# A change to a kernel

A Trainium2 kernel in Tile for eight cores. Each change is traced through the code before it is run; then its result is given, and at the end why.

## The inputs

From the reference program:

~~~python
kernel_name = 'mk_adj_preln_d2_adj_r2_cf1188'
~~~

The reference program's inputs, by name, type and shape, before any split over the cores:

~~~text
x: bfloat16 [2048, 512]
adj: bfloat16 [2048, 2048]
L1_gnn_W: bfloat16 [8, 512, 64]
L1_gnn_a1: bfloat16 [8, 64]
L1_gnn_a2: bfloat16 [8, 64]
L1_gnn_W1: bfloat16 [256, 512]
L1_gnn_b1: bfloat16 [256]
L1_gnn_W2: bfloat16 [128, 256]
L1_gnn_b2: bfloat16 [128]
L1_gnn_W3: bfloat16 [256, 128]
L1_gnn_b3: bfloat16 [256]
L1_gnn_W4: bfloat16 [512, 256]
L1_gnn_b4: bfloat16 [512]
~~~

## The kernel

This version passes the check below.

~~~python
import contextlib
from concourse.libnrt import PhysicalAddress, get_dma_mask_from_physical, logical_to_physical_core_id
from concourse import mybir
import concourse.bass as bass
BF = mybir.dt.bfloat16
F32 = mybir.dt.float32
ALU = mybir.AluOpType
AF = mybir.ActivationFunctionType
AX = mybir.AxisListType
GROUPS = [list(range(8))]
SPLIT = [(9, 13, 7)] * 3 + [(8, 12, 6)] * 3 + [(9, 12, 6)] * 2
KA, KB, KC = 8, 13, 12
I32 = mybir.dt.int32
BIG = 1e30
LIMIT = 60.0
NWARM = 11
def input_shard_spec():
    return {}
def kernel(tc, ins, outs):
    nc = tc.nc
    V, A, P, T = nc.vector, nc.scalar, nc.gpsimd, nc.tensor
    x, adj = ins["x"], ins["adj"]
    out = outs[0]
    A.preload_act_table_set("natural_log_exp_and_others")
    def gather(dst, src, i):
        inc = cc.remote_dma_broadcast_einops(dst, src, remote_sem=cc.sems[i], repeat="R p f -> S p R f")
        cc.wait_inc(cc.sems[i], inc, acquire=[dst])
    with contextlib.ExitStack() as es:
        sb = es.enter_context(tc.sbuf_pool(name="sb", bufs=1))
        pt = es.enter_context(tc.psum_pool(name="pt", bufs=2))
        pm = es.enter_context(tc.psum_pool(name="pm", bufs=3))
        pa = es.enter_context(tc.psum_pool(name="pa", bufs=3))
        ident = sb.tile([128, 128], BF, name="ident")
        onesf = sb.tile([128, 128], BF, name="onesf")
        P.memset(onesf[:], 1.0)
        P.affine_select(ident[:], onesf[:], pattern=[[-1, 128]], compare_op=ALU.is_equal, fill=0.0,
                        base=0, channel_multiplier=1)
        stat = sb.tile([128, 8, 4], F32, name="stat")
        zf0 = sb.tile([128, 4096], BF, name="zf0")
        zf1 = sb.tile([128, 4096], BF, name="zf1")
        zf1c = [zf1[:, c * 2048:(c + 1) * 2048].rearrange("p (r f) -> p r f", r=8) for c in range(2)]
        zf0c = [zf0[:, c * 2048:(c + 1) * 2048].rearrange("p (r f) -> p r f", r=8) for c in range(2)]
        dall = sb.tile([128, 8, 16], F32, name="dall")
        wst = [sb.tile([128, 8, 3, 2, 66], BF, name=f"wst{j}") for j in range(4)]
        cl = sb.tile([128, 8, 128], BF, name="cl")
        P.memset(cl[:], 0.0)
        P.memset(cl[0:16], 1.0)
        fin = [zf0[:].rearrange("p (r f) -> p r f", r=8), zf1[:].rearrange("p (r f) -> p r f", r=8)]
        cc = es.enter_context(tc.collective(replica_groups=GROUPS, sems=13,
                                            shared_outs=[stat[:], zf0[:], zf1[:], dall[:], cl[:], *(w[:] for w in wst)]))
        ET = mybir.EngineType
        es.enter_context(tc.manual_schedule(engines={ET.PE, ET.Activation, ET.DVE, ET.Pool}))
        zeros = sb.tile([128, 512], BF, name="zeros")
        V.memset(zeros[:], 0.0)
        brow = sb.tile([128, 2, 2, 128], BF, name="brow")
        P.memset(brow[:], 0.0)
        epst = sb.tile([128, 1], F32, name="epst")
        V.memset(epst[:], 1e-5)
        rr = sb.tile([128, 8, 256], BF, name="rr")
        V.memset(rr[:], 0.0)
        V.tensor_scalar(rr[0:8], ident[0:8, 0:8].unsqueeze(2).to_broadcast([8, 8, 256]), -1.0, None, op0=ALU.mult)
        sel = sb.tile([16, 8], BF, name="sel")
        P.tensor_tensor(sel[:], ident[0:16, 8:16], ident[0:16, 0:8], op=ALU.subtract)
        rsel = sb.tile([128, 4, 128], BF, name="rsel")
        P.memset(rsel[:], 0.0)
        P.tensor_copy(rsel[0:16], ident[0:16, 8:12].unsqueeze(2).to_broadcast([16, 4, 128]))
        r16 = sb.tile([128, 256], BF, name="r16")
        P.memset(r16[:], 0.0)
        sgn = sb.tile([16, 2], F32, name="sgn")
        P.memset(sgn[:, 0:1], -0.8)
        P.memset(sgn[0:8, 0:1], 0.0)
        identf = sb.tile([128, 128], F32, name="identf")
        P.tensor_copy(identf[:], ident[:])
        rd_ = nc.dram_tensor("rd_", (4, 256), BF)
        l0_cm = tc.sbuf_pool(name="l0", bufs=1)
        l0 = l0_cm.__enter__()
        row0 = nc.sync.partition_id() * 256
        arow = l0.tile([128, 2, 2048], BF, name="arow")
        acol = l0.tile([128, 16, 256], BF, name="acol")
        xo = sb.tile([128, 2, 512], BF, name="xo")
        xf = l0.tile([128, 16, 512], BF, name="xf")
        nc.sync.dma_start(out=xo[:], in_=x[bass.ds(row0, 256), :].rearrange("(t p) f -> p t f", p=128))
        for q in range(4):
            nc.sync.dma_start(out=arow[:, :, q * 512:(q + 1) * 512],
                              in_=adj[bass.ds(row0, 256), q * 512:(q + 1) * 512].rearrange("(t p) m -> p t m", p=128))
        for q in range(4):
            nc.sync.dma_start(out=acol[:, q * 4:(q + 1) * 4, :],
                              in_=adj[q * 512:(q + 1) * 512, bass.ds(row0, 256)].rearrange("(k p) n -> p k n", p=128))
        def load_x(lo, hi):
            nc.sync.dma_start(out=xf[:, lo:hi, :], in_=x[lo * 128:hi * 128, :].rearrange("(k p) f -> p k f", p=128))
        load_x(0, 4)
        load_x(4, 7)
        heat = pa.tile([128, 512], F32, name="heat", tag="acc")
        def warm(n):
            for _ in range(n):
                T.matmul(heat[:], lhsT=zeros[:, 0:128], rhs=zeros[:], start=True, stop=True, skip_group_check=True)
        warm(8)
        st = sb.tile([128, 2, 6], F32, name="st")
        mv = sb.tile([128, 2, 2], F32, name="mv")
        for t in range(2):
            V.bn_stats(st[:, t, :], xo[:, t, :])
            V.bn_aggr(mv[:, t, :], st[:, t, :])
        vare = sb.tile([128, 2], F32, name="vare")
        nmean = sb.tile([128, 2], F32, name="nmean")
        V.tensor_scalar(vare[:], mv[:, :, 1], 1e-5, None, op0=ALU.add)
        sqv = sb.tile([128, 2], F32, name="sqv")
        V.tensor_scalar(nmean[:], mv[:, :, 0], -1.0, None, op0=ALU.mult)
        rsum = sb.tile([128, 2, 5], F32, name="rsum")
        V.memset(rsum[:, :, 4:5], 1.0)
        junk = l0.tile([128, 2, 512], BF, name="junk")
        at = sb.tile([128, 16, 256], BF, name="at")
        sp = l0.tile([128, 16, 256], BF, name="sp")
        rs = sb.tile([128, 2], F32, name="rs")
        tps = []
        degp = pm.tile([128, 2], F32, name="degp", tag="mm")
        T.matmul(degp[:], lhsT=zeros[:, 0:128], rhs=zeros[:, 0:2], start=True, stop=False, skip_group_check=True)
        def sum_cols(q):
            for k in range(q * 4, q * 4 + 4):
                for t in range(2):
                    T.matmul(degp[:, t:t + 1], lhsT=acol[:, k, t * 128:(t + 1) * 128], rhs=onesf[:, 0:1], start=False,
                             stop=k == 15, skip_group_check=True)
        def sum_rows(q):
            A.activation(junk[:, 0, :], arow[:, 0, q * 512:(q + 1) * 512], AF.Copy, scale=0.5, accum_out=rsum[:, 0, q:q + 1])
            V.tensor_scalar(junk[:, 1, :], arow[:, 1, q * 512:(q + 1) * 512], 0.5, 0.0, op0=ALU.mult, op1=ALU.add,
                            accum_out=rsum[:, 1, q:q + 1])
        def turn(q):
            tps.append(pt.tile([128, 4, 256], BF, name="tp", tag="tp"))
            for kk in range(4):
                for t in range(2):
                    k = q * 4 + kk
                    T.transpose(tps[q][:, kk, t * 128:(t + 1) * 128], arow[:, t, k * 128:(k + 1) * 128], ident[:])
        def keep(eng, q):
            (eng.copy if eng is A else eng.tensor_copy)(at[:, q * 4:(q + 1) * 4, :], tps[q][:])
        def add_s(q):
            V.tensor_tensor(sp[:, q * 4:(q + 1) * 4, :], at[:, q * 4:(q + 1) * 4, :], acol[:, q * 4:(q + 1) * 4, :], op=ALU.add)
        sum_rows(0)
        turn(0)
        keep(A, 0)
        sum_rows(1)
        turn(1)
        keep(V, 1)
        sum_rows(2)
        sum_rows(3)
        turn(2)
        turn(3)
        for q in range(4):
            sum_cols(q)
        keep(A, 2)
        keep(V, 3)
        V.tensor_reduce(rs[:], rsum[:], axis=AX.X, op=ALU.add)
        A.activation(sqv[:], vare[:], AF.Ln)
        A.activation(sqv[:], sqv[:], AF.Exp, scale=0.5)
        add_s(0)
        add_s(1)
        warm(NWARM)
        deg = sb.tile([128, 2], F32, name="deg")
        qq_ = sb.tile([128, 2], F32, name="qq_")
        pay = sb.tile([128, 2, 2], F32, name="pay")
        dinv = sb.tile([128, 2], F32, name="dinv")
        dhal = sb.tile([128, 2], F32, name="dhal")
        V.scalar_tensor_tensor(deg[:], degp[:], 0.5, rs[:], op0=ALU.mult, op1=ALU.add)
        V.scalar_tensor_tensor(qq_[:], deg[:], 1e-30, vare[:], op0=ALU.max, op1=ALU.mult)
        add_s(2)
        A.activation(qq_[:], qq_[:], AF.Ln)
        A.activation(qq_[:], qq_[:], AF.Exp, scale=-0.5)
        V.scalar_tensor_tensor(pay[:, :, 0], deg[:], 0.0, qq_[:], op0=ALU.is_gt, op1=ALU.mult)
        V.tensor_mul(pay[:, :, 1], nmean[:], pay[:, :, 0])
        gather(stat[:], pay[:].rearrange("p t c -> p (t c)"), 0)
        for k in (7, 10, 13):
            V.tensor_copy(xf[:, k, 0:1], pay[:, 0, 0:1])
        add_s(3)
        load_x(7, 10)
        load_x(10, 13)
        load_x(13, 16)
        wsb = sb.tile([128, 4, 8, 64], BF, name="wsb")
        ab = sb.tile([128, 2, 512], BF, name="ab")
        w1 = sb.tile([128, 2, 512], BF, name="w1")
        w2 = sb.tile([128, 256], BF, name="w2")
        w3 = sb.tile([128, 2, 128], BF, name="w3")
        w4 = sb.tile([128, 4, 256], BF, name="w4")
        bb = sb.tile([128, 1], BF, name="bb")
        b4 = sb.tile([128, 512], BF, name="b4")
        for tl in (wsb[:, 0, 0, 0:1], wsb[:, 1, 0, 0:1], wsb[:, 2, 0, 0:1], wsb[:, 3, 0, 0:1], ab[:, 0, 0:1], ab[:, 1, 0:1],
                   w2[:, 0:1], w3[:, 0, 0:1]):
            P.tensor_copy(tl, pay[:, 0, 0:1])
        for i in range(2):
            nc.sync.dma_start(out=ab[:, i, :], in_=ins[f"L1_gnn_a{i + 1}"][:, :].flatten().partition_broadcast(128))
        for kt in range(4):
            nc.sync.dma_start(out=wsb[:, kt], in_=ins["L1_gnn_W"][:, kt * 128:(kt + 1) * 128, :].rearrange("h p d -> p h d"))
        nc.sync.dma_start(out=w2[:], in_=ins["L1_gnn_W2"][:, :])
        nc.sync.dma_start(out=w3[:], in_=ins["L1_gnn_W3"][:, :].rearrange("(t p) f -> p t f", p=128))
        go = l0.tile([128, 2, 512], BF, name="go")
        V.tensor_mul(dinv[:], sqv[:], pay[:, :, 0])
        V.tensor_scalar(dhal[:], dinv[:], 0.5, None, op0=ALU.mult)
        for t in range(2):
            P.tensor_scalar(go[:, t, :], xo[:, t, :], pay[:, t, 0:1], pay[:, t, 1:2], op0=ALU.mult, op1=ALU.add)
            P.tensor_scalar(go[:, t, :], go[:, t, :], 0.0, dinv[:, t:t + 1], op0=ALU.max, op1=ALU.mult)
        g = l0.tile([128, 16, 512], BF, name="g")
        for k in range(16):
            sc, bi = stat[:, k // 2, (k % 2) * 2:(k % 2) * 2 + 1], stat[:, k // 2, (k % 2) * 2 + 1:(k % 2) * 2 + 2]
            if k in (1, 3, 6, 8, 10, 12, 14):
                A.activation(g[:, k, :], xf[:, k, :], AF.Relu, bias=bi, scale=sc)
                continue
            eng = V
            eng.tensor_scalar(g[:, k, :], xf[:, k, :], sc, bi, op0=ALU.mult, op1=ALU.add)
            if k in (0, 2, 15):
                eng.tensor_scalar(g[:, k, :], g[:, k, :], 0.0, None, op0=ALU.max)
            elif k in (5, 9, 13):
                two = g[:, 4:6, :] if k == 5 else g[:, k - 2:k + 1:2, :]
                V.tensor_scalar(two, two, 0.0, None, op0=ALU.max)
        wa = sb.tile([128, 4, 2, 8], BF, name="wa")
        wt = l0.tile([128, 4, 2, 8, 64], BF, name="wt")
        waf = sb.tile([128, 4, 2, 8], F32, name="waf")
        def mul_wa(eng, i, c):
            eng.tensor_tensor(wt[:, c, i], wsb[:, c], ab[:, i, :].rearrange("p (h d) -> p h d", h=8), op=ALU.mult)
        def sum_wa(i, c):
            V.tensor_reduce(waf[:, c, i, :], wt[:, c, i], axis=AX.X, op=ALU.add)
        mask = sb.tile([128, 16, 256], BF, name="mask")
        mbias = sb.tile([128, 16 - KC, 256], BF, name="mbias")
        flip = sb.tile([128, KB - KA, 256], mybir.dt.uint16, name="flip")
        atg = at[:].rearrange("p (r t) n -> p t r n", t=2)
        zo = [l0.tile([128, 512], BF, name=f"zo{t}") for t in range(2)]
        zps = [pm.tile([128, 512], F32, name="zp", tag="mm") for t in range(2)]
        for t, k in [(t, k) for k in range(7) for t in range(2)] + [(t, k) for t in range(2) for k in range(7, 16)]:
            T.matmul(zps[t][:], lhsT=sp[:, k, t * 128:(t + 1) * 128], rhs=g[:, k, :], start=k == 0, stop=k == 15)
        mul_wa(P, 0, 0)
        for t in range(2):
            for c in range(2):
                cs = slice(c * 256, c * 256 + 256)
                V.scalar_tensor_tensor(zo[t][:, cs], zps[t][:, cs], dhal[:, t:t + 1], go[:, t, cs], op0=ALU.mult, op1=ALU.add)
                gather((zf1c if t else zf0c)[c], zo[t][:, cs], ((1, 10), (2, 12))[t][c])
            if t == 0:
                for c in range(1, 3):
                    mul_wa(P, 0, c)
                sum_wa(0, 0)
                V.tensor_scalar(flip[:], atg[:, 1, KA - 8:KB - 8], 0.0, 32768.0, op0=ALU.is_le, op1=ALU.mult)
            else:
                for tl in (w1[:, 0, 0:1], w4[:, 0, 0:1], bb[:], brow[0:1, 0, 0, 0:1], brow[0:1, 1, 0, 0:1], b4[:, 0:1]):
                    P.tensor_copy(tl, zo[1][0:tl.shape[0], 0:1])
                mul_wa(P, 0, 3)
                for c in range(4):
                    mul_wa(P, 1, c)
                nc.sync.dma_start(out=w1[:], in_=ins["L1_gnn_W1"][:, :].rearrange("(t p) f -> p t f", p=128))
                nc.sync.dma_start(out=b4[:], in_=ins["L1_gnn_b4"][:].partition_broadcast(128))
                nc.sync.dma_start(out=w4[:], in_=ins["L1_gnn_W4"][:, :].rearrange("(t p) f -> p t f", p=128))
                nc.sync.dma_start(out=bb[:], in_=ins["L1_gnn_b2"][:].rearrange("(t p) -> p t", p=128))
                nc.sync.dma_start(out=brow[0:1, 0], in_=ins["L1_gnn_b1"][:].rearrange("(x t p) -> x t p", x=1, p=128))
                nc.sync.dma_start(out=brow[0:1, 1], in_=ins["L1_gnn_b3"][:].rearrange("(x t p) -> x t p", x=1, p=128))
                sum_wa(0, 1)
                sum_wa(0, 2)
                V.tensor_scalar(mask[:].rearrange("p (t r) n -> p t r n", t=2), atg, 0.0, None, op0=ALU.is_gt)
                sum_wa(0, 3)
        V.tensor_copy(wa[:, :, 1], waf[:, :, 0])
        V.tensor_scalar(mbias[:], atg[:, 1, KC - 8:8], 0.0, -BIG, op0=ALU.is_le, op1=ALU.mult)
        for c in range(4):
            sum_wa(1, c)
        V.tensor_copy(wa[:, :, 0], waf[:, :, 1])
        bf32 = sb.tile([128, 1], F32, name="bf32")
        w1t = sb.tile([128, 4, 256], BF, name="w1t")
        w2t = sb.tile([128, 2, 128], BF, name="w2t")
        w3t = sb.tile([128, 256], BF, name="w3t")
        w4t = sb.tile([128, 2, 512], BF, name="w4t")
        tp = pt.tile([128, 4, 128], BF, name="tp2", tag="tp")
        for c in range(2):
            T.transpose(tp[:, c, :], w2[:, c * 128:(c + 1) * 128], ident[:])
            T.transpose(tp[:, 2 + c, :], w3[:, c, :], ident[:])
        A.copy(w2t[:], tp[:, 0:2, :])
        A.copy(w3t[:], tp[:, 2:4, :].rearrange("p a b -> p (a b)"))
        st2 = sb.tile([128, 2, 6], F32, name="st2")
        mv2 = sb.tile([128, 2, 2], F32, name="mv2")
        rs2 = sb.tile([128, 2], F32, name="rs2")
        nb2 = sb.tile([128, 2], F32, name="nb2")
        h2 = sb.tile([128, 2, 512], BF, name="h2")
        h2t = sb.tile([128, 4, 256], BF, name="h2t")
        yps = [pm.tile([128, 512], F32, name="yp", tag="mm") for t in range(2)]
        for t in range(2):
            T.matmul(yps[t][:], lhsT=ident[:], rhs=xo[:, t, :], start=True, stop=False, skip_group_check=True)
        for c in range(2):
            for t in range(2):
                for r in range(8):
                    T.matmul(yps[t][:, c * 256:c * 256 + 256], lhsT=at[:, r * 2, t * 128:(t + 1) * 128], rhs=zf0c[c][:, r, :],
                             start=False, stop=False, skip_group_check=True)
        for c in range(2):
            for t in range(2):
                for r in range(8):
                    T.matmul(yps[t][:, c * 256:c * 256 + 256], lhsT=at[:, r * 2 + 1, t * 128:(t + 1) * 128], rhs=zf1c[c][:, r, :],
                             start=False, stop=c == 1 and r == 7, skip_group_check=True)
        l0_cm.__exit__(None, None, None)
        at_cm = tc.sbuf_pool(name="att", bufs=1)
        ap_ = at_cm.__enter__()
        wk_cm = tc.sbuf_pool(name="wk", bufs=2)
        wk = wk_cm.__enter__()
        dpt = pm.tile([128, 288], F32, name="dp", tag="mm")
        dp = dpt[:, 0:32].rearrange("p (t h) -> p t h", t=2)
        dst = dpt[0:16, 32:288]
        wps = {}
        def make_d(t):
            for c in range(4):
                T.matmul(dp[:, t, :], lhsT=h2t[:, c, t * 128:(t + 1) * 128], rhs=wa[:, c].rearrange("p a h -> p (a h)"), start=c == 0, stop=c == 3)
        def make_w(g, t):
            if t == 0:
                wps[g] = (pm if g else pa).tile([128, 2, 2, 2, 64], F32, name="wp", tag="mm" if g else "acc")
            for j in range(2):
                for c in range(4):
                    T.matmul(wps[g][:, j, t].rearrange("p a d -> p (a d)"), lhsT=h2t[:, c, t * 128:(t + 1) * 128],
                             rhs=wsb[:, c, g * 4 + j * 2:g * 4 + j * 2 + 2].rearrange("p h d -> p (h d)"), start=c == 0, stop=c == 3)
        def ln_stats(t):
            V.bn_stats(st2[:, t, :], yps[t][:])
            V.bn_aggr(mv2[:, t, :], st2[:, t, :])
        def ln_scale(t):
            A.activation(rs2[:, t:t + 1], mv2[:, t, 1:2], AF.Ln, bias=epst[:, 0:1])
            A.activation(rs2[:, t:t + 1], rs2[:, t:t + 1], AF.Exp, scale=-0.5)
        def ln_turn(t, lo, hi, copy):
            hp = pt.tile([128, hi - lo, 128], BF, name=f"tph{hi - lo}", tag="tp")
            for c in range(lo, hi):
                T.transpose(hp[:, c - lo, :], h2[:, t, c * 128:(c + 1) * 128], ident[:])
            copy(h2t[:, lo:hi, t * 128:(t + 1) * 128], hp[:])
        w1p = pa.tile([128, 4, 256], BF, name="w1p", tag="acc")
        w4p = pa.tile([128, 2, 512], BF, name="w4p", tag="acc")
        for c in range(4):
            for t in range(2):
                T.transpose(w1p[:, c, t * 128:(t + 1) * 128], w1[:, t, c * 128:(c + 1) * 128], ident[:])
        ln_stats(0)
        V.tensor_scalar(nb2[:, 0:1], mv2[:, 0, 0:1], -1.0, None, op0=ALU.mult)
        A.activation(h2[:, 0, :], yps[0][:], AF.Relu, bias=nb2[:, 0:1])
        ln_stats(1)
        for c in range(2):
            V.tensor_scalar(h2[:, 1, c * 256:c * 256 + 256], yps[1][:, c * 256:c * 256 + 256], mv2[:, 1, 0:1], 0.0, op0=ALU.subtract, op1=ALU.max)
        ln_scale(0)
        for c in range(2):
            for t in range(4):
                T.transpose(w4p[:, c, t * 128:(t + 1) * 128], w4[:, t, c * 128:(c + 1) * 128], ident[:])
        ln_turn(0, 0, 4, A.copy)
        ln_scale(1)
        ln_turn(1, 0, 2, V.tensor_copy)
        ln_turn(1, 2, 4, V.tensor_copy)
        A.copy(w1t[:], w1p[:])
        make_d(0)
        make_d(1)
        flat = "p c n -> p (c n)"
        V.tensor_copy(w4t[:].rearrange(flat)[:, 0:256], w4p[:].rearrange(flat)[:, 0:256])
        make_w(0, 0)
        dso = sb.tile([128, 16, 2], F32, name="dso")
        vo = sb.tile([128, 2, 8], F32, name="vo")
        vr = sb.tile([128, 2, 8], F32, name="vr")
        co = sb.tile([128, 8], F32, name="co")
        clo = sb.tile([8, 128], BF, name="clo")
        rb = ap_.tile([128, 8, 256], BF, name="rb")
        c2 = ap_.tile([128, 16, 8, 2], BF, name="c2")
        negc = ap_.tile([128, 16, 8], F32, name="negc")
        who = ap_.tile([128, 4, 3, 2, 66], BF, name="who")
        def send_w(j):
            vj = vr[:, :, j * 2:j * 2 + 2].unsqueeze(3)
            V.tensor_tensor(who[:, j, 0:2, :, 0:64], wps[j // 2][:, j % 2], vj.to_broadcast([128, 2, 2, 64]), op=ALU.mult)
            (P if j else V).tensor_tensor(who[:, j, 2], who[:, j, 1], co[:, j * 2:j * 2 + 2].unsqueeze(2).to_broadcast([128, 2, 66]), op=ALU.mult)
            gather(wst[j][:].rearrange("p r t h d -> p r (t h d)"), who[:, j].rearrange("p t h d -> p (t h d)"), 4 + j)
        def make_rr(j):
            P.tensor_tensor(rr[0:16, 2 * j:2 * j + 2, :], r16[0:16].unsqueeze(1).to_broadcast([16, 2, 256]),
                            sel[:, 2 * j:2 * j + 2].unsqueeze(2).to_broadcast([16, 2, 256]), op=ALU.mult)
        V.tensor_tensor(dso[:].rearrange("p h t -> p t h"), dp, rs2[:].unsqueeze(2).to_broadcast([128, 2, 16]), op=ALU.mult)
        gather(dall[:], dso[:, 0:8].rearrange("p h t -> p (h t)"), 3)
        V.tensor_scalar(vo[:].rearrange("p t h -> p h t"), dso[:, 0:8], 60.0, -60.0, op0=ALU.min, op1=ALU.max)
        V.tensor_copy(w4t[:].rearrange(flat)[:, 256:1024], w4p[:].rearrange(flat)[:, 256:1024])
        for t in range(2):
            T.transpose(dst[:, t * 128:(t + 1) * 128], dso[:, :, t], identf[:])
        A.activation(vo[:], vo[:], AF.Exp, scale=0.2)
        A.activation(r16[0:16, :], dst, AF.Exp, scale=sgn[:, 0:1])
        A.activation(clo[:], dst[0:8, 128:256], AF.Exp, scale=0.8)
        gather(cl[0:8], clo[:], 11)
        make_rr(0)
        for h in range(2, 8):
            nc.sync.dma_start(out=rr[8 + h:9 + h, h, :], in_=r16[8 + h:9 + h, :])
        nc.sync.dma_start(out=rd_[:, :], in_=r16[12:16, :])
        nc.sync.dma_start(out=rb[:, 4:8, :].rearrange("p h n -> p (h n)"), in_=rd_[:, :].flatten().partition_broadcast(128))
        A.activation(co[:], dso[:, 0:8, 1], AF.Exp, scale=0.8)
        make_w(0, 1)
        rps = [pa.tile([128, 2, 256], F32, name="rp", tag="acc") for j in range(2)]
        for h in range(4):
            T.matmul(rps[h // 2][:, h % 2, :], lhsT=rsel[:, h, :], rhs=r16[:], start=True, stop=True, skip_group_check=True)
        V.tensor_tensor(vr[:], vo[:], rs2[:].unsqueeze(2).to_broadcast([128, 2, 8]), op=ALU.mult)
        for j in range(4):
            V.tensor_copy(who[:, j, 0:2, :, 64:66], vo[:, :, j * 2:j * 2 + 2].unsqueeze(3).to_broadcast([128, 2, 2, 2]))
        send_w(0)
        def make_c2(t, lo, hi):
            A.activation(c2[:, t * 8 + lo:t * 8 + hi], dall[:, lo:hi].rearrange("p r (h t) -> p r h t", t=2)[:, :, :, t].unsqueeze(3).to_broadcast([128, hi - lo, 8, 2]), AF.Exp, scale=0.8)
        make_c2(0, 0, 8)
        make_c2(1, 0, 1)
        A.copy(rb[:, 0, :], rps[0][:, 0, :])
        make_c2(1, 1, 8)
        A.activation(negc[:, KA:KB], c2[:, KA:KB, :, 0], AF.Copy, scale=-1.0)
        A.copy(rb[:, 1, :], rps[0][:, 1, :])
        enct = ap_.tile([128, 4, 256], BF, name="enct")
        accs, ens = {}, {}
        xms = {}
        def flip_r(h):
            lo, hi = SPLIT[h][:2]
            xms[h] = wk.tile([128, 4, 256], BF, name="xm")
            P.tensor_tensor(xms[h][:, 0:hi - lo].rearrange("p k n -> p (k n)").bitcast(I32).rearrange("p (k n) -> p k n", n=128),
                            rb[:, h, :].bitcast(I32).unsqueeze(1).to_broadcast([128, hi - lo, 128]),
                            flip[:, lo - KA:hi - KA].rearrange("p k n -> p (k n)").bitcast(I32).rearrange("p (k n) -> p k n", n=128), op=ALU.add)
        flip_r(0)
        qs = {}
        def head(h, ts=(0, 1), mid=None, late=None):
            j, b = h // 2, h % 2
            K1, K2, P1 = SPLIT[h]
            four = "p k (n two) -> p k n two"
            n = slice(ts[0] * 128, ts[-1] * 128 + 128)
            w = 128 * len(ts)
            sfx = "" if len(ts) == 2 else "h"
            xd = wk.tile([128, 9, 256], BF, name="xd")
            if ts[0] == 0:
                qs[h] = [wk.tile([128, m, 256], BF, name=f"q{i}", bufs=4) for i, m in enumerate((7, 3, 4, 4))]
            qd, qp, qc, qa = qs[h]
            V.tensor_tensor(xd[:, 0:K1, n].rearrange(four, two=2),
                            rb[:, h, n].unsqueeze(1).to_broadcast([128, K1, w]).rearrange(four, two=2),
                            c2[:, 0:K1, h, :].unsqueeze(2).to_broadcast([128, K1, w // 2, 2]), op=ALU.max)
            if mid:
                mid()
            V.tensor_tensor(qd[:, 0:P1, n], xd[:, 0:P1, n], mask[:, 0:P1, n], op=ALU.mult)
            def relus():
                for k in range(K1, K2):
                    A.activation(qc[:, k - K1, n], xms[h][:, k - K1, n], AF.Relu, bias=negc[:, k, h:h + 1])
            def ranks():
                for k in range(K2, 16, 512 // w):
                    g = min(512 // w, 16 - k)
                    gp = pt.tile([128, g, w], F32, name=f"gp{g}", tag="tp")
                    T.matmul(gp[:], lhsT=ident[:], rhs=mbias[:, k - KC:k - KC + g, n], start=True, stop=False, skip_group_check=True)
                    for i in range(g):
                        T.matmul(gp[:, i, :], lhsT=cl[:, k + i - 8, :], rhs=rr[:, h, n], start=False, stop=True, skip_group_check=True)
                    if late:
                        late()
                    A.activation(qa[:, k - K2:k - K2 + g, n], gp[:], AF.Relu)
            if h:
                relus()
            if h < 7 and ts[0] == 0:
                flip_r(h + 1)
            P.tensor_tensor(qp[:, 0:K1 - P1, n], xd[:, P1:K1, n], mask[:, P1:K1, n], op=ALU.mult)
            if h < 3:
                send_w(h + 1)
            ranks()
            if not h:
                relus()
            def mm(part):
                if b == 0 and part == 0:
                    accs[j, ts] = pa.tile([128, len(ts), 2, 65], F32, name="acc" + sfx, tag="acc")
                    T.matmul(accs[j, ts][:].rearrange("p t a d -> p (t a d)"), lhsT=zeros[:, 0:128], rhs=zeros[:, 0:130 * len(ts)],
                             start=True, stop=False, skip_group_check=True)
                acc = accs[j, ts]
                for t in ts if part == 0 else ():
                    for k in range(K1, 16):
                        T.matmul(acc[:, t - ts[0], b, :], lhsT=mask[:, k, t * 128:(t + 1) * 128], rhs=wst[j][:, k % 8, 2, b, 0:65],
                                 start=False, stop=False, skip_group_check=True)
                for t in ts:
                    for k in [*range(P1), *range(K1, 16)] if part == 0 else range(P1, K1):
                        q, i = (qd, k) if k < P1 else (qp, k - P1) if k < K1 else (qc, k - K1) if k < K2 else (qa, k - K2)
                        T.matmul(acc[:, t - ts[0], b, :], lhsT=q[:, i, t * 128:(t + 1) * 128], rhs=wst[j][:, k % 8, k // 8, b, 0:65],
                                 start=False, stop=k == K1 - 1, skip_group_check=True)
            return mm
        zzs, ees, zps_, ens, tps = {}, {}, {}, {}, {}
        far = sb.tile([128, 4], F32, name="far")
        bad = sb.tile([128, 1], BF, name="bad")
        flag = sb.tile([1, 1], mybir.dt.int32, name="flag")
        def check_range():
            V.tensor_reduce(far[:, 0:1], dall[:].rearrange("p r c -> p (r c)"), axis=AX.X, op=ALU.max, apply_absolute_value=True)
            V.tensor_reduce(far[:, 3:4], dso[:, 8:16].rearrange("p h t -> p (h t)"), axis=AX.X, op=ALU.max, apply_absolute_value=True)
        def check_rows():
            V.tensor_reduce(far[:, 1:2], accs[0, (0, 1)][:, :, 0, 64], axis=AX.X, op=ALU.min)
            V.tensor_scalar(far[:, 2:3], far[:, 1:2], 0.0, None, op0=ALU.is_le)
            V.tensor_tensor(far[:, 0:1], far[:, 0:1], far[:, 3:4], op=ALU.max)
            V.scalar_tensor_tensor(bad[:], far[:, 0:1], LIMIT, far[:, 2:3], op0=ALU.is_gt, op1=ALU.add)
        def sum_bad():
            fp = pm.tile([1, 1], F32, name="fp", tag="mm")
            T.matmul(fp[:], lhsT=onesf[:, 0:1], rhs=bad[:], start=True, stop=True)
            return fp
        def slow_attention(sl):
            onesl = sl.tile([128, 128], F32, name="onesl")
            diag = sl.tile([128, 4, 128], F32, name="diag")
            yes = sl.tile([128, 2048], BF, name="yes")
            no = sl.tile([128, 2048], BF, name="no")
            e = sl.tile([128, 2048], F32, name="e")
            pr = sl.tile([128, 2048], BF, name="pr")
            prt = sl.tile([128, 4, 128], BF, name="prt")
            iv = sl.tile([128, 8, 2, 8], F32, name="iv")
            top = sl.tile([128, 4], F32, name="top")
            zs = sl.tile([128, 64], F32, name="zs")
            es_ = sl.tile([128, 64], F32, name="es_")
            ens_ = sl.tile([128, 2, 64], BF, name="ens_")
            V.memset(onesl[:], 1.0)
            dv = dall[:].rearrange("p r (c t) -> p r t c", t=2)
            V.tensor_scalar(iv[:], dv, 60.0, -60.0, op0=ALU.min, op1=ALU.max)
            A.activation(iv[:], iv[:], AF.Exp, scale=-0.2)
            for t in range(2):
                for q in range(4):
                    mp = pt.tile([128, 4, 128], BF, name="mkp", tag="tp")
                    for kk in range(4):
                        T.transpose(mp[:, kk], mask[:, q * 4 + kk, t * 128:t * 128 + 128], ident[:])
                    V.tensor_copy(yes[:, q * 512:q * 512 + 512], mp[:].rearrange("p a m -> p (a m)"))
                V.tensor_scalar(no[:], yes[:], 1.0, 9e15, op0=ALU.subtract, op1=ALU.mult)
                for h in range(8):
                    j, b = h // 2, h % 2
                    for q in range(4):
                        ep = pt.tile([128, 512], F32, name="ep", tag="tp")
                        for kk in range(4):
                            i = q * 4 + kk
                            V.tensor_scalar(diag[:, kk], identf[:], dv[:, i % 8, i // 8, h:h + 1], None, op0=ALU.mult)
                        T.matmul(ep[:], lhsT=onesl[:], rhs=diag[:].rearrange("p a m -> p (a m)"), start=True, stop=True)
                        V.tensor_scalar(e[:, q * 512:q * 512 + 512], ep[:], dso[:, 8 + h, t:t + 1], None, op0=ALU.add)
                    V.scalar_tensor_tensor(e[:], e[:], 0.2, e[:], op0=ALU.mult, op1=ALU.max)
                    V.tensor_tensor(e[:], e[:], yes[:], op=ALU.mult)
                    V.tensor_tensor(e[:], e[:], no[:], op=ALU.add)
                    V.tensor_reduce(top[:, 0:1], e[:], axis=AX.X, op=ALU.max)
                    V.tensor_scalar(e[:], e[:], top[:, 0:1], None, op0=ALU.subtract)
                    A.activation(pr[:], e[:], AF.Exp, accum_out=top[:, 1:2])
                    zp = pt.tile([128, 64], F32, name="zps", tag="tp")
                    for q in range(4):
                        pp = pt.tile([128, 4, 128], BF, name="pp", tag="tp")
                        for kk in range(4):
                            i = q * 4 + kk
                            T.transpose(pp[:, kk], pr[:, i * 128:i * 128 + 128], ident[:])
                            V.tensor_scalar(prt[:, kk], pp[:, kk], iv[:, i % 8, i // 8, h:h + 1], None, op0=ALU.mult)
                            T.matmul(zp[:], lhsT=prt[:, kk], rhs=wst[j][:, i % 8, i // 8, b, 0:64], start=i == 0, stop=i == 15)
                    V.reciprocal(top[:, 2:3], top[:, 1:2])
                    V.tensor_scalar(zs[:], zp[:], top[:, 2:3], None, op0=ALU.mult)
                    V.tensor_scalar(es_[:], zs[:], 0.0, None, op0=ALU.min)
                    A.activation(es_[:], es_[:], AF.Exp)
                    V.scalar_tensor_tensor(ens_[:, b], es_[:], -1.0, zs[:], op0=ALU.add, op1=ALU.max)
                    if b:
                        pe_ = pt.tile([128, 128], BF, name="pe_", tag="tp")
                        T.transpose(pe_[:], ens_[:].rearrange("p a d -> p (a d)"), ident[:])
                        A.copy(enct[:, j, t * 128:t * 128 + 128], pe_[:])
            for t in range(2):
                new_banks(t)
                for j in range(4):
                    add_w1(j, t)
        def norm_a(j):
            acc = accs[j, (0, 1)]
            rd = wk.tile([128, 2, 2], F32, name="rd")
            zz = zzs[j] = wk.tile([128, 2, 2, 64], F32, name="zz")
            ees[j] = wk.tile([128, 2, 2, 64], F32, name="ee")
            zps_[j] = wk.tile([128, 2, 2, 64], F32, name="zp2")
            V.reciprocal(rd[:], acc[:, :, :, 64])
            yield
            V.tensor_tensor(zz[:], acc[:, :, :, 0:64], rd[:].unsqueeze(3).to_broadcast([128, 2, 2, 64]), op=ALU.mult)
            yield
            V.tensor_scalar(zps_[j][:], zz[:], 0.0, -1.0, op0=ALU.max, op1=ALU.add)
        def norm_b(j):
            A.activation(ees[j][:], zzs[j][:], AF.Exp)
        def norm_c(j):
            en = ens[j, (0, 1)] = wk.tile([128, 2, 2, 64], BF, name="en2")
            V.scalar_tensor_tensor(en[:], ees[j][:], 1.0, zps_[j][:], op0=ALU.min, op1=ALU.add)
        def last_a(ts):
            acc = accs[3, ts]
            rd = wk.tile([128, 2], F32, name="rd1")
            zz = zzs[3, ts] = wk.tile([128, 2, 64], F32, name="zz1")
            zp = wk.tile([128, 2, 64], F32, name="zp1")
            ee = wk.tile([128, 2, 64], F32, name="ee1")
            en = ens[3, ts] = wk.tile([128, 1, 2, 64], BF, name="en1")
            V.reciprocal(rd[:], acc[:, 0, :, 64])
            V.tensor_tensor(zz[:], acc[:, 0, :, 0:64], rd[:].unsqueeze(2).to_broadcast([128, 2, 64]), op=ALU.mult)
            A.activation(ee[:], zz[:], AF.Exp)
            V.tensor_scalar(zp[:], zz[:], 0.0, -1.0, op0=ALU.max, op1=ALU.add)
            return lambda: V.scalar_tensor_tensor(en[:, 0], ee[:], 1.0, zp[:], op0=ALU.min, op1=ALU.add)
        def norm_d(j, ts=(0, 1)):
            tp = tps[j, ts] = (pm if len(ts) == 2 else pt).tile([128, 128 * len(ts)], BF, name=f"tpe{len(ts)}", tag="mm" if len(ts) == 2 else "tp")
            for i in range(len(ts)):
                T.transpose(tp[:, i * 128:(i + 1) * 128], ens[j, ts][:, i].rearrange("p a d -> p (a d)"), ident[:])
        def norm_e(j, ts=(0, 1), copy=A.copy):
            copy(enct[:, j, ts[0] * 128:ts[-1] * 128 + 128], tps[j, ts][:])
        def add_bias(ps, i):
            T.matmul(ps[:].rearrange("p a n -> p (a n)"), lhsT=zeros[:, 0:128], rhs=zeros[:, 0:256], start=True, stop=False, skip_group_check=True)
            for o in range(2):
                T.matmul(ps[:, o, :], lhsT=brow[:, i, o, :], rhs=onesf[:], start=False, stop=False, skip_group_check=True)
        o1p, o3p = {}, {}
        def new_banks(t):
            o1p[t] = pa.tile([128, 2, 128], F32, name=f"o1p{t}", tag="acc")
            add_bias(o1p[t], 0)
        def new_bank3(t):
            o3p[t] = (pa if t else pm).tile([128, 2, 128], F32, name=f"o3p{t}", tag="acc" if t else "mm")
            add_bias(o3p[t], 1)
        def add_w1(j, t):
            for o in range(2):
                T.matmul(o1p[t][:, o, :], lhsT=w1t[:, j, o * 128:(o + 1) * 128], rhs=enct[:, j, t * 128:(t + 1) * 128],
                         start=False, stop=j == 3, skip_group_check=True)
        ta, tb = (0,), (1,)
        o1 = ap_.tile([128, 2, 2, 128], BF, name="o1")
        o2 = ap_.tile([128, 2, 128], BF, name="o2")
        o3 = ap_.tile([128, 2, 2, 128], BF, name="o3")
        mms, nrm = {}, {}
        def step(j):
            if j not in nrm:
                nrm[j] = norm_a(j)
            next(nrm[j], None)
        for h in range(6):
            if h == 5:
                norm_b(0)
            mms[h] = head(h, mid={4: lambda: step(0), 5: lambda: norm_c(0)}.get(h))
            if h == 0:
                make_w(1, 0)
                make_w(1, 1)
                A.copy(rb[:, 2:4, :], rps[1][:])
                V.tensor_copy(bf32[:], bb[:])
            elif h == 1:
                for t in range(2):
                    T.matmul(yps[t][:], lhsT=ident[:], rhs=b4[:], start=False, stop=True, skip_group_check=True)
            elif h == 2:
                check_range()
            if h >= 2:
                mms[h - 2](1)
            if h == 3:
                step(0)
            elif h == 4:
                step(0)
                check_rows()
            elif h == 5:
                fp = sum_bad()
                V.tensor_copy(flag[:], fp[:])
                step(1)
            if h >= 1:
                mms[h - 1](0)
        norm_d(0)
        mms[6, 0] = head(6, ta, mid=lambda: step(1), late=lambda: norm_b(1))
        norm_e(0)
        step(1)
        mms[4](1)
        mms[5](0)
        mms[7, 0] = head(7, ta, mid=lambda: norm_c(1))
        unsafe = nc.values_load(flag[:], engines=[ET.PE, ET.Activation, ET.DVE], min_val=0, max_val=256)
        mms[5](1)
        step(2)
        mms[6, 0](0)
        norm_d(1)
        norm_e(1)
        mms[6, 1] = head(6, tb, mid=lambda: step(2), late=lambda: norm_b(2))
        step(2)
        mms[6, 0](1)
        mms[7, 0](0)
        mms[7, 0](1)
        def last_ta():
            last_c = last_a(ta)
            norm_c(2)
            last_c()
        def turn_ta():
            mms[6, 1](0)
            norm_d(2)
            mms[6, 1](1)
            norm_d(3, ta)
            norm_e(3, ta, V.tensor_copy)
            norm_e(2, copy=V.tensor_copy)
        mms[7, 1] = head(7, tb, mid=last_ta, late=turn_ta)
        def relu(dst, src, bias=None):
            A.activation(dst, src, AF.Relu, **({} if bias is None else {"bias": bias}))
        def keep_warm(n):
            for _ in range(n):
                T.matmul(heat2[0][:], lhsT=zeros[:, 0:128], rhs=zeros[:], start=True, stop=True, skip_group_check=True)
        heat2 = []
        def mlp(t, n=0):
            if t:
                relu(o1[:, t], o1p[t][:])
            else:
                V.tensor_scalar(o1[:, t], o1p[t][:], 0.0, None, op0=ALU.max)
            keep_warm(n)
            yield
            o2p = pt.tile([128, 128], F32, name="o2p", tag="tp")
            for c in range(2):
                T.matmul(o2p[:], lhsT=w2t[:, c, :], rhs=o1[:, t, c, :], start=c == 0, stop=c == 1)
            relu(o2[:, t], o2p[:], bf32[:, 0:1])
            new_bank3(t)
            keep_warm(n)
            yield
            for o in range(2):
                T.matmul(o3p[t][:, o, :], lhsT=w3t[:, o * 128:(o + 1) * 128], rhs=o2[:, t, :], start=False, stop=True, skip_group_check=True)
            relu(o3[:, t], o3p[t][:])
            keep_warm(n)
            yield
            for c in range(2):
                T.matmul(yps[t][:], lhsT=o3[:, t, c, :], rhs=w4t[:, c, :], start=False, stop=c == 1, skip_group_check=True)
            if t:
                A.copy(fin[t][:, 0, :], yps[t][:])
            else:
                V.tensor_copy(fin[t][:, 0, :], yps[t][:])
        def usual_end():
            new_banks(0)
            for j in (0, 1, 3, 2):
                add_w1(j, 0)
            m0 = mlp(0)
            next(m0)
            mms[7, 1](0)
            next(m0)
            mms[7, 1](1)
            last_c = last_a(tb)
            next(m0)
            last_c()
            new_banks(1)
            for j in range(3):
                add_w1(j, 1)
            norm_d(3, tb)
            norm_e(3, tb)
            for _ in m0:
                pass
            add_w1(3, 1)
            heat2.append(pa.tile([128, 512], F32, name="heat2", tag="acc"))
            for _ in mlp(1, 1):
                pass
        with tc.If(unsafe == 0, preferred_fallthrough_block=True) as usual:
            usual_end()
        with usual.Else():
            with tc.sbuf_pool(name="sl", bufs=1) as sl:
                slow_attention(sl)
            for t in range(2):
                for _ in mlp(t):
                    pass
        wk_cm.__exit__(None, None, None)
        orow = out[:, :].rearrange("(r t p) f -> p r t f", p=128, t=2)
        nc.sync.dma_start(out=orow[:, 0, 0, :], in_=fin[0][:, 0, :])
        for arm in tc.SwitchCoreId([ET.Pool], n=128):
            node, here, rank = arm.node_id_4, int(arm) % 128, arm.logical % 8
            def physical(r):
                return logical_to_physical_core_id(arm.logical - rank + r, node, trn_type="TRN2")
            root = PhysicalAddress.from_phys(physical(0), node_id=node)
            for t in range(2):
                if rank:
                    cc.remote_dma(fin[t][:, rank, :], fin[t][:, 0, :], remote_sem=cc.sems[8 + t], pid=root.pnc, routing_id=root.rid,
                                  dma_engine_mask=get_dma_mask_from_physical(here, physical(0)))
                else:
                    inc = sum(get_dma_mask_from_physical(physical(r), here).bit_count() for r in range(1, 8))
                    cc.wait_inc(cc.sems[8 + t], inc, acquire=[fin[t][:, 1:8, :]])
        nc.sync.dma_start(out=orow[:, 1:8, 0, :], in_=fin[0][:, 1:8, :])
        nc.sync.dma_start(out=orow[:, 0, 1, :], in_=fin[1][:, 0, :])
        nc.sync.dma_start(out=orow[:, 1:8, 1, :], in_=fin[1][:, 1:8, :])
        at_cm.__exit__(None, None, None)
~~~

## The check

Each version is built for the chip and then run in the instruction-level simulator with its race detector on. The run must end, and the outputs must be finite and agree with the reference within bounds. A version can fail by a data race, a semaphore race, a deadlock, NaN or inf, wrong values, a read of memory that it has not written, or a refusal by the build. The simulator fills memory that was never written with NaN and refuses most reads of bytes that still belong to an earlier tile. Tile gives a tile its slot at its first write; tiles of one tag take their slots in the order in which the code first writes them, while other ready work may be reordered; a deadlock over slots is found when the kernel is built. The race detector takes semaphore waits and drains, with what follows from them, as order. Queue order serves between TensorE's matmuls and transposes, except in the row-tile case below; on another engine it does not order a compute instruction's write after an earlier compute instruction's read, whatever the distance. It also counts as data races, when nothing orders them, two engines on one PSUM bank and 32-partition quadrant, reads included; two matmuls from different row tiles of one tiling mode into one bank and quadrant; and two Pool instructions in which different Q7 cores both read or both write the same 16 partitions, the cores being counted from each operand's start partition. A wait on an engine's compute instruction covers its earlier compute instructions. Most reads of SBUF or PSUM bytes last written under another tensor's name are refused, padding included.

## Change 1, to the kernel above

~~~diff
--- before.py
+++ after.py
@@ -529,7 +529,8 @@
                         T.transpose(pe_[:], ens_[:].rearrange("p a d -> p (a d)"), ident[:])
                         A.copy(enct[:, j, t * 128:t * 128 + 128], pe_[:])
             for t in range(2):
-                new_banks(t)
+                if t:
+                    new_banks(t)
                 for j in range(4):
                     add_w1(j, t)
         def norm_a(j):
@@ -641,6 +642,7 @@
             last_c()
         def turn_ta():
             mms[6, 1](0)
+            new_banks(0)
             norm_d(2)
             mms[6, 1](1)
             norm_d(3, ta)
@@ -679,14 +681,13 @@
             else:
                 V.tensor_copy(fin[t][:, 0, :], yps[t][:])
         def usual_end():
-            new_banks(0)
             for j in (0, 1, 3, 2):
                 add_w1(j, 0)
             m0 = mlp(0)
             next(m0)
             mms[7, 1](0)
+            mms[7, 1](1)
             next(m0)
-            mms[7, 1](1)
             last_c = last_a(tb)
             next(m0)
             last_c()
@@ -698,7 +699,7 @@
             for _ in m0:
                 pass
             add_w1(3, 1)
-            heat2.append(pa.tile([128, 512], F32, name="heat2", tag="acc"))
+            heat2.append(pt.tile([128, 512], F32, name="heat2", tag="tp"))
             for _ in mlp(1, 1):
                 pass
         with tc.If(unsafe == 0, preferred_fallthrough_block=True) as usual:
~~~

### Trace

1. The hunks, in order:
 - `slow_attention`: `new_banks(t)` runs only for `t = 1`; this touches `o1p[0]` (pool `pa`, tag "acc").
 - `turn_ta`: gains `new_banks(0)` after `mms[6, 1](0)`, so `o1p[0]` is allocated and seeded before the `If`.
 - `usual_end`: loses `new_banks(0)`, and `mms[7, 1](1)` moves ahead of the second `next(m0)`; this touches `accs[3, (1,)]` and the PE order.
 - `heat2`: moves from `pa`/"acc" (3 slots) to `pt`/"tp" (2 slots), 512 × 4 = 2048 bytes per partition.

2. Does `turn_ta` run exactly once? It is the `late` of `head(7, tb)`. There `w = 128`, `K2 = 12`, so `range(12, 16, 4)` makes one trip with g = 4. One call, so one `o1p[0]`, and `if late: late()` runs before `usual_end`. It closes there.

3. Is a slot of "acc" free for `o1p[0]`? The late tiles are first written in this order: accs[1], accs[2], accs[3,ta], accs[3,tb], `o1p[0]`. accs[3,tb] is first written by `mms[6, 1](0)`, one line earlier, so the live set is accs[3,ta], accs[3,tb] and at most accs[2]. accs[2] is read by the first two steps of `norm_a(2)`: the reciprocal after `mms[5](1)`, and the `zz` multiply at `mid=lambda: step(2)` of `head(6, tb)`. Both are written before `head(7, tb)` and depend only on earlier matmuls. PE waits for DVE work already ahead in DVE's order, so there is no cycle.

4. Could DVE wait on something behind the new PE lines? `last_ta` reads accs[3,ta], finished by `mms[7, 0](1)`, earlier on PE. The `gp` read by ACT needs only matmuls issued before `late()`. `norm_d(2)` and `norm_d(3, ta)` follow the bias matmuls and need `en` tiles made by `last_ta`, the `mid` of the same head. No loop arises.

5. Are the operands of `add_bias` ready? It reads `zeros`, `brow[:, 0, o, :]` and `onesf`. `brow` was cleared and filled by DMA far earlier, under the same name, and Tile puts the wait on it. The first matmul has `start=True` over 256 columns, seeding all of [128, 2, 128].

6. `o1p[0]` now has users in both arms. Does either arm miss or double the bias? Usual: no `new_banks(0)`, then four `add_w1(j, 0)` with `start=False` onto the seeded bank. Else: `if t:` skips t = 0 and `add_w1` accumulates likewise. Only one arm executes, so the sum is bias plus four terms in each. By the Trainium skill's PSUM page, `first_mm` clears bits only in its own bank, and live tiles never share one, so the bits of `o1p[0]` survive. `yps` is already written before the `If` and accumulated in both arms.

7. With `o1p[0]` held until the Else is traced, do the other tiles fit in "acc"? Pessimistically, let accs[3,tb] also keep its slot through the arm. One slot remains. `o1p[1]` takes accs[3,ta]'s slot, read out by `last_a(ta)`. `o3p[1]` is first written in the second stage of `mlp(1)`, after `relu(o1[:, t], o1p[t][:])` has read `o1p[1]`, so it can take that slot. Else has the same order. Even this case closes, because `heat2` no longer asks for an "acc" slot.

8. Does `heat2` fit in "tp"? First writes in the usual arm: o2p(0), tpe1 from `norm_d(3, tb)`, heat2, o2p(1). heat2 takes o2p(0)'s slot, read by the `o2` relu; o2p(1) takes tpe1's, read by `norm_e(3, tb)`. heat2 stays live across three `keep_warm(1)` calls, but only one other "tp" tile is live meanwhile. Its 2048 bytes are one bank. `mlp(0)` runs with n = 0 and so never indexes the empty list.

9. Moved `mms[7, 1](1)`: it reads `qp` (Pool) and `wst[3]`, and allocates nothing. It still follows part 0 and precedes `last_a(tb)`, so the reciprocal sees a complete accumulator. Its `stop` flag at `k == K1 - 1` is unchanged. The second `next(m0)` merely issues o2p later; its input `o1[:, 0]` is made by DVE without needing anything behind.

10. Bank conflicts: every reused bank passes through a tile release that waits for its ACT or DVE readers, and the matmuls here use the full array, so row tiles do not enter.

11. Weighing: the riskiest access is the bank of `o1p[0]`, opened outside the `If` and held over both arms. The step count of `norm_a(2)` and the `o1p[1]` read before `new_bank3(1)` close it. No fault was found; the forecast is that the version passes.

Verdict before the run: it passes the check (chance of passing: 88 in 100).

### Result

The version passed the check.

## Why change 1 passed

A near version deadlocked:

~~~text
concourse.bass_interp.DeadlockException: Deadlock detected!
Tile o3p1_1440 (needed by I-1441, InstMatmult from kernel.py::571) is waiting for a slot of tag 'acc' of pool 'pa' (bufs=3); all of that tag's slots are held by acch_1324, heat2_1433, o1p0_1346.
If the tiles on a line above must be live at the same time, raise bufs= for their tag or give some of them another tag.
Core 0, ins I-1442, InstMatmult from kernel.py::573 deadlocked waiting for instruction I-1441, InstMatmult from kernel.py::571 to start in instruction I-1442
Core 0, ins I-1443, InstMatmult from kernel.py::573 deadlocked waiting for instruction I-1441, InstMatmult from kernel.py::571 to start in instruction I-1443
[cut]
~~~

From that version to this one:

~~~diff
--- before.py
+++ after.py
@@ -700,5 +700,5 @@
                 pass
             add_w1(3, 1)
-            heat2.append(pa.tile([128, 512], F32, name="heat2", tag="acc"))
+            heat2.append(pt.tile([128, 512], F32, name="heat2", tag="tp"))
             for _ in mlp(1, 1):
                 pass
~~~

The tightest place is tag "acc" of pool `pa`, three slots, inside `usual_end`. The change seeds `o1p[0]` in `turn_ta`, before the `If`. That tile and accs[3,(1,)], named `acch`, are both first written outside the arm and used inside it.

The near version's message lists the holders when `o3p1_1440` asks for a slot: `acch_1324`, `heat2_1433`, `o1p0_1346`. So `acch` still counts as held at that point, though its last read in the arm, in `last_a(tb)`, comes earlier. Likely both outer tiles are released only after the `If`; the message shows the holders, not the reason.

One slot then serves `o1p[1]`, `heat2` and `o3p[1]`. `o1p[1]` gives it up after the relu in `mlp(1, 1)`. With `heat2` in `pa`, its first `keep_warm` write takes that slot and later `keep_warm` calls still need it, so `new_bank3(1)` can never start.

`heat2.append(pt.tile([128, 512], F32, name="heat2", tag="tp"))` leaves the slot to `o3p[1]`. In `pt`, two slots suffice: `heat2` lives beside `o2p` of `mlp(1, 1)`. The original kernel could keep `heat2` in "acc" because `new_banks(0)` stood inside `usual_end`.

The deciding rule, that a tile needs a free slot of its tag at its first write, comes from the message and the check's stated rules.

On a chip. No chip run of this version is shown, and a pass in the simulator leaves that open.

The trace in hindsight. Step 7 decided it: it let accs[3,tb] keep its slot through the arm, counted one slot left, and closed the case because "`heat2` no longer asks for an "acc" slot". The near version's message confirms that count, naming `acch`, `o1p0` and `heat2` as the three holders. Step 8 recounts correctly: two "tp" slots, three `keep_warm(1)` calls, and 512 × 4 = 2048 bytes, one bank.



Step 7 adopted the held slot as an assumption; the message shows it held at the point where `o3p[1]` asks for a slot. The pass settles, for the build, steps 3 and 4 on slots and cycles before the `If`, and for the simulator the conflicts of step 10 on the path that it ran. The near version shows the deadlock only in the usual arm.

To carry over. When an accumulator's first write moves ahead of an `If`, count its tag's slots inside each arm with every outer tile that either arm uses held throughout, and check that a long-lived scratch tile does not take the last slot.
